# A change to a kernel

A Trainium2 kernel in Tile for eight cores. Each change is traced through the code before it is run; then its result is given, and at the end why.

## The inputs

From the reference program:

~~~python
kernel_name = 'mk_seq_preln_d1_jaxref_r4_332231'
_drawn_inputs = setup_float32
def setup_float32(seed: int=0):
    np.random.seed(seed)
    _w = jnp.asarray
    def _L0_attn_setup():
        import jax, jax.numpy as jnp
        import numpy as np
        B, S, QD = (2, 1024, 512)
        H, D = (32, 64)
        INNER = H * D
        key = jax.random.key(0)
        ks = jax.random.split(key, 6)
        scale = 1.0 / np.sqrt(QD)
        return {'hidden_states': jax.random.normal(ks[0], (B, S, QD), dtype=jnp.float32), 'Wq': jax.random.normal(ks[1], (QD, INNER), dtype=jnp.float32) * scale, 'Wk': jax.random.normal(ks[2], (QD, INNER), dtype=jnp.float32) * scale, 'Wv': jax.random.normal(ks[3], (QD, INNER), dtype=jnp.float32) * scale, 'Wo': jax.random.normal(ks[4], (INNER, QD), dtype=jnp.float32) * (1.0 / np.sqrt(INNER)), 'bo': jax.random.normal(ks[5], (QD,), dtype=jnp.float32) * 0.01}
    _L0_attn_in = _L0_attn_setup()
    def _L0_ffn_setup():
        import jax, jax.numpy as jnp
        import numpy as np
        E, TOP_K, D, H = (8, 2, 512, 352)
        B, S = (2, 512)
        key = jax.random.key(0)
        ks = jax.random.split(key, 8)
        x = jax.random.normal(ks[0], (B, S, D), dtype=jnp.float32)
        gate_w = jax.random.normal(ks[1], (E, D), dtype=jnp.float32) * (1.0 / np.sqrt(D))
        gate_b = jax.random.normal(ks[2], (E,), dtype=jnp.float32) * 0.01
        bias = jnp.zeros((E,), dtype=jnp.float32)
        w1 = jax.random.normal(ks[3], (E, H, D), dtype=jnp.float32) * (1.0 / np.sqrt(D))
        b1 = jax.random.normal(ks[4], (E, H), dtype=jnp.float32) * 0.01
        w2 = jax.random.normal(ks[5], (E, D, H), dtype=jnp.float32) * (1.0 / np.sqrt(H))
        b2 = jax.random.normal(ks[6], (E, D), dtype=jnp.float32) * 0.01
        return {'x': x, 'gate_w': gate_w, 'gate_b': gate_b, 'bias': bias, 'w1': w1, 'b1': b1, 'w2': w2, 'b2': b2}
    _L0_ffn_in = _L0_ffn_setup()
    _d = {'L0_attn_hidden_states': _L0_attn_in['hidden_states'], 'L0_attn_Wq': _L0_attn_in['Wq'], 'L0_attn_Wk': _L0_attn_in['Wk'], 'L0_attn_Wv': _L0_attn_in['Wv'], 'L0_attn_Wo': _L0_attn_in['Wo'], 'L0_attn_bo': _L0_attn_in['bo'], 'L0_ffn_gate_w': _L0_ffn_in['gate_w'], 'L0_ffn_gate_b': _L0_ffn_in['gate_b'], 'L0_ffn_bias': _L0_ffn_in['bias'], 'L0_ffn_w1': _L0_ffn_in['w1'], 'L0_ffn_b1': _L0_ffn_in['b1'], 'L0_ffn_w2': _L0_ffn_in['w2'], 'L0_ffn_b2': _L0_ffn_in['b2']}
    _x0 = _d['L0_attn_hidden_states']
    _d['L0_attn_hidden_states'] = jax.random.normal(jax.random.fold_in(jax.random.key(0), 1), (1, 2048, 512), dtype=_x0.dtype)
    del _x0
    return _d
def setup_float32(seed=0):
    import zlib
    import numpy as np
    out = dict(_drawn_inputs(seed))
    spreads = {'L0_ffn_bias': (0.0, 0.1)}
    factors = {'L0_ffn_b1': 8.0, 'L0_ffn_b2': 8.0}
    for name, (base, spread) in spreads.items():
        noise = np.random.default_rng([zlib.crc32(name.encode()), seed]).standard_normal(out[name].shape)
        drawn = base * np.exp(spread * noise) if base else spread * noise
        out[name] = jnp.asarray(drawn.astype(out[name].dtype))
    for name, factor in factors.items():
        out[name] = (out[name] * factor).astype(out[name].dtype)
    return out
def setup_inputs():
    return {k: jnp.asarray(v).astype(jnp.bfloat16) for k, v in setup_float32(0).items()}
~~~

## The kernel

This version passes the check below.

~~~python
from contextlib import ExitStack
from concourse import bass, mybir
from concourse.kernels.custom_comms.operand import get_peer_info
from concourse.libnrt import PhysicalAddress, logical_to_physical_core_id
F32 = mybir.dt.float32
BF16 = mybir.dt.bfloat16
U32 = mybir.dt.uint32
ALU = mybir.AluOpType
ACT = mybir.ActivationFunctionType
ENG = mybir.EngineType
CORES = ("core_a", "core_b", "hbm")
G = 2816
NT = 22
def first_of_chip(arm):
    rank = arm.logical % 8
    node = arm.node_id_4
    dst = PhysicalAddress.from_phys(logical_to_physical_core_id(arm.logical - rank, node), node)
    peer = get_peer_info(arm.pa, dst)
    mask, bits = 0, [b for b in range(16) if peer.peer_dma_mask >> b & 1][-8:]
    for b in bits:
        mask |= 1 << b
    assert len(bits) == 8
    return rank, dict(pid=peer.peer_pid, routing_id=peer.peer_routing_id, dma_engine_mask=mask)
def input_shard_spec():
    return {
        "L0_attn_hidden_states": (None, CORES, None),
        "L0_ffn_w1": (None, None, CORES),
        "L0_ffn_w2": (None, CORES, None),
    }
def kernel(tc, ins, outs):
    nc = tc.nc
    x_d = ins["L0_attn_hidden_states"]
    out_d = outs[0]
    def after(later, earlier, why):
        tc.add_manual_dep(later.ins, earlier.ins.name,
                          mybir.DependencyInfo(mybir.DependencyClass.Sync, mybir.DependencyReason.DATA), reason=why)
    def behind(later, earlier):
        tc.add_manual_dep(later.ins, earlier.ins.name,
                          mybir.DependencyInfo(mybir.DependencyClass.NoSync, mybir.DependencyReason.DATA),
                          reason="engine order")
    with ExitStack() as ctx:
        const = ctx.enter_context(tc.tile_pool(name="const", bufs=1))
        big = ctx.enter_context(tc.tile_pool(name="big", bufs=1))
        work = ctx.enter_context(tc.tile_pool(name="work", bufs=2))
        PS = bass.MemoryType.PSUM
        mm = ctx.enter_context(tc.tile_pool(name="mm", bufs=2, space=PS))
        nmp = ctx.enter_context(tc.tile_pool(name="nmp", bufs=2, space=PS))
        tpp = ctx.enter_context(tc.tile_pool(name="tpp", bufs=2, space=PS))
        dram = ctx.enter_context(tc.tile_pool(name="dram", bufs=1, space=bass.MemoryType.DRAM))
        ph1 = tc.alloc_tile_pool(name="ph1", bufs=1)
        kvr = [big.tile([128, 8, 65], BF16, name=f"kvr{g}") for g in range(2)]
        kvg = [big.tile([128, 8, 65], BF16, name=f"kvg{g}") for g in range(2)]
        w1a = big.tile([128, 4, G], BF16, name="w1a")
        w2a = big.tile([128, 8, NT, 64], BF16, name="w2a")
        OUT = ((0, 0, 512), (1, 0, 256), (1, 256, 256))
        og = [big.tile([128, 8, n], BF16, name=f"og{i}") for i, (_, _, n) in enumerate(OUT)]
        nc.scalar.preload_act_table_set("silu_and_others")
        warm = const.tile([128, 512], BF16, name="warm")
        warmed = nc.vector.memset(warm[:], 0.0)
        xs = [const.tile([128, 512], BF16, name=f"xs{t}") for t in range(2)]
        for t in range(2):
            nc.sync.dma_start(out=xs[t][:], in_=x_d[0, t * 128:(t + 1) * 128, :])
        w = {}
        def load_w2(e0, e1):
            for a in range(2):
                nc.sync.dma_start(out=w2s[64 * a:64 * a + 64, e0:e1, :],
                                  in_=ins["L0_ffn_w2"][4 * a + e0:4 * a + e1].rearrange("e d h -> d e h"))
        def load_w(nm, key, c, pool):
            tl = pool.tile([128, 4, 512], BF16, name=f"{nm}{c}")
            w[nm, c] = tl
            if c == 0 and pool is ph1:
                for k in (0, 2):
                    nc.sync.dma_start(
                        out=tl[:, k:k + 2, :],
                        in_=ins[key][k * 128:k * 128 + 256, 0:512].rearrange("(k p) n -> p k n", p=128))
                    if k == 0 and nm == "wk":
                        load_w2(0, 2)
                return None
            return nc.sync.dma_start(
                out=tl[:], in_=ins[key][:, c * 512:(c + 1) * 512].rearrange("(k p) n -> p k n", p=128))
        w1s = big.tile([128, 11, 2, 64], BF16, name="w1s")
        w2s = big.tile([128, 4, 352], BF16, name="w2s")
        load_w("wk", "L0_attn_Wk", 0, ph1)
        load_w("wv", "L0_attn_Wv", 0, ph1)
        last = None
        gw = const.tile([8, 512], BF16, name="gw")
        b1r = const.tile([128, 128], BF16, name="b1r")
        behind(nc.vector.memset(b1r[:], 0.0), warmed)
        bob = const.tile([128, 512], BF16, name="bob")
        gb2 = const.tile([128, 2, 8], BF16, name="gb2")
        for c in range(1, 4):
            load_w("wk", "L0_attn_Wk", c, ph1)
            if c == 1:
                load_w2(2, 4)
            if c == 2:
                for a in range(2):
                    nc.sync.dma_start(
                        out=w1s[:, :, a, :],
                        in_=ins["L0_ffn_w1"][4 * a:4 * a + 4].rearrange("e h d -> (e h) d").rearrange(
                            "(j p) d -> p j d", p=128))
            load_w("wv", "L0_attn_Wv", c, ph1)
            if c == 3:
                nc.sync.dma_start(out=gw[:], in_=ins["L0_ffn_gate_w"][:, :])
                nc.sync.dma_start(out=b1r[0:NT, :], in_=ins["L0_ffn_b1"][:, :].flatten().rearrange("(t p) -> t p", p=128))
                nc.sync.dma_start(out=bob[:], in_=ins["L0_attn_bo"][None, :].to_broadcast([128, 512]))
                nc.sync.dma_start(out=gb2[:, 0, :], in_=ins["L0_ffn_gate_b"][None, :].to_broadcast([128, 8]))
                nc.sync.dma_start(out=gb2[:, 1, :], in_=ins["L0_ffn_bias"][None, :].to_broadcast([128, 8]))
        for c in range(4):
            last = load_w("wq", "L0_attn_Wq", c, big)
        ident = const.tile([128, 128], BF16, name="ident")
        nc.gpsimd.memset(ident[:], 1.0)
        nc.gpsimd.affine_select(out=ident[:], in_=ident[:], pattern=[[1, 128]], base=0, channel_multiplier=-1,
                                compare_op=ALU.is_equal, fill=0.0)
        neghalf = const.tile([128, 1], F32, name="neghalf")
        nc.gpsimd.memset(neghalf[:], -0.5)
        half = const.tile([128, 1], F32, name="half")
        nc.gpsimd.memset(half[:], 0.5)
        def ln_stats(src):
            st = work.tile([128, 6], F32, name="st")
            mv = work.tile([128, 2], F32, name="mv")
            rs = work.tile([128, 2], F32, name="rs")
            nc.vector.bn_stats(out=st[:], in_=src)
            nc.vector.bn_aggr(out=mv[:], in_=st[:])
            nc.vector.tensor_scalar_add(rs[:, 1:2], mv[:, 1:2], 1e-5)
            nc.gpsimd.tensor_tensor(rs[:, 0:1], rs[:, 1:2], neghalf[:], ALU.pow)
            xc = work.tile([128, 4, 8, 16], F32, name="xc")
            nc.vector.tensor_scalar_sub(xc[:], src.rearrange("p (r k q) -> p k r q", r=8, k=4), mv[:, 0:1])
            return mv, rs, xc
        xnT = big.tile([128, 4, 256], BF16, name="xnT")
        xn = []
        rs1 = [const.tile([128, 1], F32, name=f"rs1{t}") for t in range(2)]
        clamp = [const.tile([128, 1], F32, name=f"clamp{t}") for t in range(2)]
        for t in range(2):
            junk = work.tile([128, 512], BF16, name="junk")
            mean = work.tile([128, 1], F32, name="mean")
            first = nc.vector.tensor_scalar(out=junk[:], in0=xs[t][:], scalar1=1.0 / 512, scalar2=None, op0=ALU.mult,
                                            op1=ALU.add, accum_out=mean[:])
            if t == 1:
                behind(first, centered)
            xn.append(work.tile([128, 512], BF16, name="xn"))
            centered = nc.vector.tensor_scalar_sub(xn[t][:], xs[t][:], mean[:, 0:1])
        vs, pows = [], []
        for t in range(2):
            st = work.tile([128, 6], F32, name="st")
            mv = work.tile([128, 2], F32, name="mv")
            behind(nc.vector.bn_stats(out=st[:], in_=xs[t][:]), centered)
            nc.vector.bn_aggr(out=mv[:], in_=st[:])
            vs.append(work.tile([128, 1], F32, name="v"))
            centered = nc.vector.tensor_scalar_add(vs[t][:], mv[:, 1:2], 1e-5)
            pows.append(nc.gpsimd.tensor_tensor(rs1[t][:], vs[t][:], neghalf[:], ALU.pow))
        for t in range(2):
            behind(nc.gpsimd.tensor_tensor(clamp[t][:], vs[t][:], half[:], ALU.pow), pows[1])
            nc.gpsimd.tensor_scalar_mul(clamp[t][:], clamp[t][:], 1e-6)
        K = [ph1.tile([128, 2048], BF16, name=f"K{t}") for t in range(2)]
        V = [ph1.tile([128, 16, 130], BF16, name=f"V{t}") for t in range(2)]
        for t in range(2):
            nc.gpsimd.memset(V[t][:].rearrange("p a (h e) -> p (a h) e", h=2)[:, :, 64:65], 1.0)
        sched = tc.manual_schedule(engines={ENG.PE})
        ctx.enter_context(sched)
        cc = ctx.enter_context(tc.collective(
            replica_groups=[list(range(8))],
            shared_outs=[kvr[0][:], kvr[1][:], kvg[0][:], kvg[1][:], w1a[:], w2a[:], *[o[:] for o in og]], sems=8))
        s_x0, s_x1, s_g1, s_w1, s_w2, *s_o = cc.sems
        ps = mm.tile([128, 512], F32, name="ps")
        for i in range(6):
            nc.tensor.matmul(ps[:], lhsT=warm[:, 0:128], rhs=warm[:], start=True, stop=True)
        def x_tr(t):
            tp = tpp.tile([128, 4, 128], BF16, name="tp")
            for k in range(4):
                nc.tensor.transpose(tp[:, k, :], xn[t][:, k * 128:(k + 1) * 128], ident[:])
            tok = slice(t * 128, t * 128 + 128)
            nc.scalar.copy(out=xnT[:, 0:2, tok], in_=tp[:, 0:2, :])
            return nc.scalar.copy(out=xnT[:, 2:4, tok], in_=tp[:, 2:4, :])
        pay = [big.tile([128, 8, 65], BF16, name=f"pay{g}") for g in range(2)]
        kvo = [big.tile([128, 65], BF16, name=f"kvo{g}") for g in range(2)]
        w2t = big.tile([128, NT, 64], BF16, name="w2t")
        w2sf = w2s[:].rearrange("p e h -> p (e h)")
        def proj_k(c):
            for t in range(2):
                if c < 2:
                    ps = nmp.tile([128, 512], F32, name="nm")
                else:
                    ps = mm.tile([128, 512], F32, name="ps")
                for k in range(4):
                    nc.tensor.matmul(ps[:], lhsT=xnT[:, k, t * 128:(t + 1) * 128], rhs=w["wk", c][:, k, :],
                                     start=k == 0, stop=k == 3)
                e = nc.scalar.activation(out=K[t][:, c * 512:(c + 1) * 512], in_=ps[:], func=ACT.Relu,
                                     scale=rs1[t][:, 0:1])
            return e
        def proj_v(c, gather=None):
            for t in range(2):
                ps = mm.tile([128, 512], F32, name="ps")
                for k in range(4):
                    nc.tensor.matmul(ps[:], lhsT=xnT[:, k, t * 128:(t + 1) * 128], rhs=w["wv", c][:, k, :],
                                     start=k == 0, stop=k == 3)
                e = nc.vector.tensor_scalar_mul(
                    V[t][:].rearrange("p a (h e) -> p (a h) e", h=2)[:, 8 * c:8 * c + 8, 0:64],
                    ps[:].rearrange("p (a e) -> p a e", a=8), rs1[t][:, 0:1])
                if gather is not None and t == 0:
                    n, _, red = gather(0)
                    behind(red, e)
                elif gather is not None:
                    behind(e, red)
            return gather and n
        def kvpairs(g):
            ps = nmp.tile([128, 2, 512], F32, name="nm")
            for c in range(2):
                for i in range(4):
                    p = 8 * g + 4 * c + i
                    for t in range(2):
                        for h in range(2):
                            nc.tensor.matmul(ps[64 * h:64 * h + 64, c, 65 * i:65 * i + 65],
                                             lhsT=K[t][:, p * 128 + 64 * h:p * 128 + 64 * h + 64],
                                             rhs=V[t][:, p, 65 * h:65 * h + 65], start=t == 0, stop=t == 1,
                                             tile_position=(0, 64 * h))
            nc.vector.tensor_copy(out=pay[g][:].rearrange("p (c a) e -> p c (a e)", c=2), in_=ps[:, :, 0:260])
        def kv_share(g):
            n = cc.remote_dma_broadcast_einops(kvr[g][:], pay[g][:], remote_sem=(s_x0, s_x1)[g],
                                               rearrange="R P S F -> S P R F")
            trig = cc.last_trigger
            if g:
                cc.wait_inc(s_x1, n_g0 + n, acquire=[kvg[0][:], kvr[1][:]])
            else:
                cc.wait_inc(s_x0, n, acquire=[kvr[0][:]])
            return trig
        def kv_gather(g):
            with nc.allow_low_precision("summed in fp32, then rounded to the matmul's bf16"):
                red = nc.vector.reduce_sum(out=kvo[g][:], in_=kvr[g][:].rearrange("p r c -> p c r"),
                                           axis=mybir.AxisListType.X)
            n = cc.remote_dma_broadcast_einops(kvg[g][:], kvo[g][:], remote_sem=(s_x1, s_g1)[g],
                                               repeat="R p c -> S p R c")
            last = cc.last_trigger
            if g:
                cc.wait_inc(s_g1, n, acquire=[kvg[1][:]])
            return n, last, red
        w1t = big.tile([128, 11, 128], BF16, name="w1t")
        HALVES = ((0, 6), (6, 11))
        W2_HALVES = ((0, 5), (5, 11))
        def w2_tr(b):
            lo, hi = W2_HALVES[b]
            if b:
                tp = tpp.tile([128, 6, 128], BF16, name="tp")
            else:
                tp = mm.tile([128, 6, 128], BF16, name="ps")
            for j in range(lo, hi):
                nc.tensor.transpose(tp[:, j - lo, :], w2sf[:, j * 128:(j + 1) * 128], ident[:])
            return tp
        def w2_copy(b, tp):
            lo, hi = W2_HALVES[b]
            return nc.scalar.copy(out=w2t[:].rearrange("p (a j) d -> p j a d", a=2)[:, lo:hi, :, :],
                           in_=tp[:, 0:hi - lo, :].rearrange("p j (a d) -> p j a d", a=2))
        def w1_tr(b):
            lo, hi = HALVES[b]
            tp = tpp.tile([128, 6, 128], BF16, name="tp")
            for j in range(lo, hi):
                nc.tensor.transpose(tp[:, j - lo, :], w1s[:, j, :, :].rearrange("p a d -> p (a d)"), ident[:])
            nc.vector.tensor_copy(out=w1t[:, lo:hi, :], in_=tp[:, 0:hi - lo, :])
        x_tr(0)
        last_x = x_tr(1)
        behind(w2_copy(0, w2_tr(0)), last_x)
        proj_k(0)
        proj_v(0)
        proj_k(1)
        proj_v(1)
        proj_k(2)
        kvpairs(0)
        share0 = kv_share(0)
        proj_v(2)
        proj_k(3)
        n_g0 = proj_v(3, kv_gather)
        n1 = 0
        def send_w1(kk, dep=None):
            a, k = divmod(kk, 4)
            n = cc.remote_dma_broadcast_einops(
                w1a[:, k, a * 1408:a * 1408 + 1408],
                w1t[16 * kk:16 * kk + 16, :, :].rearrange("p j c -> p (j c)"), remote_sem=s_w1,
                repeat="R p c -> S (R p) c")
            if dep is not None:
                after(cc.last_trigger, dep, "behind the loads")
            return n
        iota8 = const.tile([128, 8], F32, name="iota8")
        nc.gpsimd.iota(iota8[:], pattern=[[1, 8]], base=0, channel_multiplier=0, allow_small_or_imprecise_dtypes=True)
        xb = [const.tile([128, 512], F32, name=f"xb{t}") for t in range(2)]
        for t in range(2):
            behind(nc.gpsimd.tensor_add(xb[t][:], xs[t][:], bob[:]), share0)
        gb = const.tile([128, 8], F32, name="gb")
        nc.gpsimd.tensor_add(gb[:], gb2[:, 0, :], gb2[:, 1, :])
        gwp = const.tile([128, 4, 8, 16], BF16, name="gwp")
        nc.gpsimd.memset(gwp[:], 0.0)
        behind(nc.gpsimd.tensor_copy(out=gwp[0:8], in_=gw[:].rearrange("e (r k q) -> e k r q", r=8, k=4)), share0)
        cT = [const.tile([128, 128], BF16, name=f"cT{t}") for t in range(2)]
        cbl = [const.tile([128, 128], BF16, name=f"cbl{t}") for t in range(2)]
        for t in range(2):
            nc.gpsimd.memset(cbl[t][:], 0.0)
        gwT = const.tile([128, 4, 8], BF16, name="gwT")
        b1T = const.tile([128, NT], F32, name="b1T")
        def small_tr():
            tp = tpp.tile([128, 4 * 8 + NT], F32, name="tp")
            for k in range(4):
                nc.tensor.matmul(tp[:, 8 * k:8 * k + 8], lhsT=gwp[:, k, :, :].rearrange("e r q -> e (r q)"),
                                 rhs=ident[:, 0:8], start=True, stop=True)
            nc.tensor.matmul(tp[:, 32:32 + NT], lhsT=b1r[:], rhs=ident[:, 0:NT], start=True, stop=True)
            nc.vector.tensor_copy(out=gwT[:].rearrange("p a b -> p (a b)"), in_=tp[:, 0:32])
            nc.vector.tensor_copy(out=b1T[:], in_=tp[:, 32:32 + NT])
        qT = big.tile([128, 16, 256], BF16, name="qT")
        def qproj(j, between=lambda: None):
            ps = mm.tile([128, 2, 256], F32, name="ps")
            for i in range(2):
                if i:
                    between()
                p = 2 * j + i
                for k in range(4):
                    nc.tensor.matmul(ps[:, i, :], lhsT=w["wq", p // 4][:, k, (p % 4) * 128:(p % 4 + 1) * 128],
                                     rhs=xnT[:, k, :], start=k == 0, stop=k == 3)
            nc.scalar.activation(out=qT[:, 2 * j:2 * j + 2, :], in_=ps[:], func=ACT.Relu)
        qproj(0)
        kvpairs(1)
        ph1.release()
        ph2 = ctx.enter_context(tc.tile_pool(name="ph2", bufs=1, reuse_waits="tile"))
        wo = []
        for c in range(4):
            wo.append(big.tile([128, 4, 512], BF16, name=f"wo{c}"))
        def load_wo(c, dep=None):
            d = nc.sync.dma_start(
                out=wo[c][:],
                in_=ins["L0_attn_Wo"][c * 512:(c + 1) * 512, :].rearrange("(k p) n -> p k n", p=128))
            if dep is not None:
                after(d, dep, "behind the exchange")
            return d
        load_wo(0, kv_share(1))
        w1_tr(0)
        qproj(1)
        w1_tr(1)
        qproj(2)
        small_tr()
        n1 = send_w1(0)
        _, x2t, red = kv_gather(1)
        for c in range(1, 4):
            d = load_wo(c, x2t)
        for kk in range(1, 3):
            n1 += send_w1(kk)
        for kk in range(3, 8):
            n1 += send_w1(kk, d)
        cc.wait_inc(s_w1, n1, acquire=[w1a[:]])
        qproj(3)
        aT = [ph2.tile([128, 16, 128], BF16, name=f"aT{t}") for t in range(2)]
        aN = [ph2.tile([128, 16, 2, 64], BF16, name=f"aN{t}") for t in range(2)]
        def attn(*slots, first=None):
            ps = nmp.tile([128, 2, 512], F32, name="nm")
            i = 0
            for t, p0, n in slots:
                for p in range(p0, p0 + n):
                    for h in range(2):
                        nc.tensor.matmul(ps[:, h, 65 * i:65 * i + 65],
                                         lhsT=qT[64 * h:64 * h + 64, p, t * 128:(t + 1) * 128],
                                         rhs=kvg[p // 8][64 * h:64 * h + 64, p % 8, :], start=True, stop=True,
                                         tile_position=(64 * h, 0))
                    i += 1
            rc = work.tile([128, 2, 7], F32, name="rc")
            pv = ps[:, :, 0:65 * i].rearrange("p h (a e) -> p h a e", e=65)
            a = 0
            for t, p0, n in slots:
                e = nc.vector.tensor_scalar_max(rc[:, :, a:a + n], pv[:, :, a:a + n, 64], clamp[t][:, 0:1])
                a += n
            if first is not None:
                behind(e, first)
            nc.vector.reciprocal(rc[:, :, 0:i], rc[:, :, 0:i])
            a = 0
            for t, p0, n in slots:
                nc.vector.tensor_mul(aN[t][:, p0:p0 + n, :, :].rearrange("p a h e -> p h a e"),
                                     pv[:, :, a:a + n, 0:64],
                                     rc[:, :, a:a + n].unsqueeze(3).to_broadcast([128, 2, n, 64]))
                a += n
        def attn_tr(t, b):
            tp = tpp.tile([128, 8, 128], BF16, name="tp")
            for i in range(8):
                nc.tensor.transpose(tp[:, i, :], aN[t][:, b * 8 + i, :, :].rearrange("p h e -> p (h e)"), ident[:])
            for i, j in ((0, 2), (2, 4), (4, 8)):
                nc.scalar.copy(out=aT[t][:, b * 8 + i:b * 8 + j, :], in_=tp[:, i:j, :])
        x2 = [ph2.tile([128, 512], F32, name=f"x2{t}") for t in range(2)]
        xT = ph2.tile([128, 4, 2, 128], BF16, name="xT")
        xTl = ph2.tile([128, 4, 2, 128], BF16, name="xTl")
        cb = [ph2.tile([128, 8, 128], BF16, name=f"cb{t}") for t in range(2)]
        hs = ph2.tile([128, NT, 2, 128], BF16, name="hs")
        hw = ph2.tile([128, NT, 2, 128], BF16, name="hw")
        acc = {}
        def wo_mm(t, lo, hi):
            if lo == 0:
                acc[t] = mm.tile([128, 512], F32, name="ps")
            for p in range(lo, hi):
                nc.tensor.matmul(acc[t][:], lhsT=aT[t][:, p, :], rhs=wo[p // 4][:, p % 4, :],
                                 start=p == 0, stop=p == 15)
        hilo = {}
        gate = {}
        b2g = [[ph2.tile([128, 512], BF16, name=f"b2g{t}{j}") for j in range(2)] for t in range(2)]
        def ln2(t):
            nc.vector.tensor_add(x2[t][:], acc[t][:], xb[t][:])
            mv, rs, xc = ln_stats(x2[t][:])
            hi = work.tile([128, 4, 8, 16], BF16, name="hi")
            lo = work.tile([128, 4, 8, 16], BF16, name="lo")
            nc.vector.tensor_scalar_mul(hi[:], xc[:], rs[:, 0:1])
            nc.vector.scalar_tensor_tensor(out=lo[:], in0=xc[:], scalar=rs[:, 0:1], in1=hi[:], op0=ALU.mult,
                                           op1=ALU.subtract)
            hilo[t] = hi, lo
        def ln2_tr(t, which):
            src, dst = hilo[t][which], (xT, xTl)[which]
            tp = tpp.tile([128, 4, 128], BF16, name="tp")
            for k in range(4):
                nc.tensor.transpose(tp[:, k, :], src[:, k, :, :].rearrange("p r q -> p (r q)"), ident[:])
            if t == 0 and which == 0:
                nc.scalar.copy(out=dst[:, :, t, :], in_=tp[:])
            else:
                nc.vector.tensor_copy(out=dst[:, :, t, :], in_=tp[:])
        def score(t):
            sps = tpp.tile([128, 8], F32, name="tp")
            n = 0
            for src in (xT, xTl):
                for k in range(4):
                    nc.tensor.matmul(sps[:], lhsT=src[:, k, t, :], rhs=gwT[:, k, :], start=n == 0, stop=n == 7)
                    n += 1
            sc = work.tile([128, 8], F32, name="sc")
            nc.vector.tensor_add(sc[:], sps[:], gb[:])
            m8 = work.tile([128, 8], F32, name="m8")
            ix = work.tile([128, 8], U32, name="ix")
            ixf = work.tile([128, 2], F32, name="ixf")
            nc.vector.max(out=m8[:], in_=sc[:])
            df = work.tile([128, 1], F32, name="df")
            nc.vector.tensor_sub(df[:], m8[:, 0:1], m8[:, 1:2])
            nc.vector.max_index(out=ix[:], in_max=m8[:], in_values=sc[:])
            for j in range(2):
                nc.gpsimd.indirect_dma_start(b2g[t][j][:], None, ins["L0_ffn_b2"][:, :],
                                             bass.IndirectOffsetOnAxis(ap=ix[:, j:j + 1], axis=0))
            nc.vector.tensor_copy(out=ixf[:], in_=ix[:, 0:2])
            th = work.tile([128, 1], F32, name="th")
            nc.scalar.activation(out=th[:], in_=df[:], func=ACT.Tanh, scale=0.5)
            pp = work.tile([128, 2], F32, name="pp")
            nc.vector.tensor_scalar(out=pp[:, 0:1], in0=th[:], scalar1=0.5, scalar2=0.5, op0=ALU.mult, op1=ALU.add)
            nc.vector.tensor_scalar(out=pp[:, 1:2], in0=th[:], scalar1=-0.5, scalar2=0.5, op0=ALU.mult, op1=ALU.add)
            c1 = work.tile([128, 8], F32, name="c1")
            c2 = work.tile([128, 8], F32, name="c2")
            nc.vector.tensor_scalar(out=c1[:], in0=iota8[:], scalar1=ixf[:, 0:1], scalar2=pp[:, 0:1],
                                    op0=ALU.is_equal, op1=ALU.mult)
            nc.vector.tensor_scalar(out=c2[:], in0=iota8[:], scalar1=ixf[:, 1:2], scalar2=pp[:, 1:2],
                                    op0=ALU.is_equal, op1=ALU.mult)
            gate[t] = pp, nc.vector.tensor_add(cbl[t][:, 0:8], c1[:], c2[:])
        def add_b2(t, earlier):
            for j in range(2):
                behind(nc.vector.scalar_tensor_tensor(out=x2[t][:], in0=b2g[t][j][:], scalar=gate[t][0][:, j:j + 1],
                                                      in1=x2[t][:], op0=ALU.mult, op1=ALU.add), earlier)
        def comb_t(t):
            tp = tpp.tile([128, 128], BF16, name="tp")
            nc.tensor.transpose(tp[:], cbl[t][:], ident[:])
            nc.vector.tensor_copy(out=cT[t][:], in_=tp[:])
            cd = dram.tile([8, 128], BF16, name=f"cd{t}")
            nc.sync.dma_start(out=cd[:], in_=cT[t][0:8, :])
            nc.sync.dma_start(out=cb[t][:].rearrange("p e c -> p (e c)"),
                              in_=cd[:].rearrange("e c -> (e c)")[None, :].to_broadcast([128, 1024]))
        def s1(t, b):
            lo, hi = 4 * b, min(NT, 4 * b + 4)
            if b % 3 == 2:
                ps = nmp.tile([128, 4, 128], F32, name="nm")
            else:
                ps = mm.tile([128, 4, 128], F32, name="ps")
            for tt in range(lo, hi):
                for k in range(4):
                    nc.tensor.matmul(ps[:, tt - lo, :], lhsT=w1a[:, k, tt * 128:(tt + 1) * 128], rhs=xT[:, k, t, :],
                                     start=k == 0, stop=k == 3)
            for tt in range(lo, hi):
                nc.scalar.activation(out=hs[:, tt, t, :], in_=ps[:, tt - lo, :], func=ACT.Silu,
                                     bias=b1T[:, tt:tt + 1])
        def weigh(t):
            for tt in range(NT):
                e0, e1 = (tt * 128) // 352, (tt * 128 + 127) // 352
                last = nc.vector.tensor_mul(hw[:, tt, t, :], hs[:, tt, t, :], cb[t][:, e1, :])
                if e0 != e1:
                    a = e1 * 352 - tt * 128
                    last = nc.vector.tensor_mul(hw[0:a, tt, t, :], hs[0:a, tt, t, :], cb[t][0:a, e0, :])
            return last
        def s2(t, r0, r1):
            n = r1 - r0
            ps = nmp.tile([128, 2, 512], F32, name="nm")
            o = ps[:, 0, 0:64 * n]
            for tt in range(NT):
                nc.tensor.matmul(o.rearrange("p (r d) -> p r d", r=n), lhsT=hw[:, tt, t, :],
                                 rhs=w2a[:, r0:r1, tt, :], start=tt == 0, stop=tt == NT - 1)
            i = t + (t and r0 // 4)
            out = og[i][:, 0, 64 * r0 - OUT[i][1]:64 * r1 - OUT[i][1]]
            nc.vector.tensor_add(out, o, x2[t][:, 64 * r0:64 * r1])
        def emit(*pieces):
            for arm in tc.SwitchCoreId([ENG.Pool, ENG.SP], n=256):
                rank, route = first_of_chip(arm)
                for i, c0, c1 in pieces:
                    t, o0, n = OUT[i]
                    if rank:
                        cc.remote_dma(og[i][:, rank, c0:c1], og[i][:, 0, c0:c1], remote_sem=s_o[i], **route)
                    elif c1 == n:
                        cc.wait_inc(s_o[i], 56 * sum(p[0] == i for p in pieces), acquire=[og[i][:]])
                        nc.sync.dma_start(
                            out=out_d[0, :, o0:o0 + n].rearrange("(r t p) d -> t p r d", r=8, t=2)[t], in_=og[i][:])
        attn((0, 0, 6), first=red)
        attn((1, 0, 6))
        qproj(4)
        qproj(5)
        qproj(6, lambda: (attn((0, 6, 4)), attn((1, 6, 4))))
        qproj(7)
        attn_tr(0, 0)
        w2_copy(1, w2_tr(1))
        attn((0, 10, 6))
        attn((1, 10, 6))
        wo_mm(0, 0, 4)
        attn_tr(1, 0)
        n2 = cc.remote_dma_broadcast_einops(
            w2a[:].rearrange("p r a b -> p r (a b)"), w2t[:].rearrange("p a b -> p (a b)"), remote_sem=s_w2,
            repeat="R p c -> S p R c")
        cc.wait_inc(s_w2, n2, acquire=[w2a[:]])
        wo_mm(0, 4, 7)
        attn_tr(0, 1)
        attn_tr(1, 1)
        wo_mm(0, 7, 16)
        ln2(0)
        wo_mm(1, 0, 13)
        ln2_tr(0, 0)
        wo_mm(1, 13, 15)
        ln2_tr(0, 1)
        wo_mm(1, 15, 16)
        s1(0, 0)
        score(0)
        ln2(1)
        s1(0, 1)
        s1(0, 2)
        s1(0, 3)
        ln2_tr(1, 0)
        s1(0, 4)
        ln2_tr(1, 1)
        comb_t(0)
        s1(0, 5)
        score(1)
        s1(1, 0)
        s1(1, 1)
        s1(1, 2)
        comb_t(1)
        add_b2(0, gate[1][1])
        weigh(0)
        s1(1, 3)
        s1(1, 4)
        s1(1, 5)
        s2(0, 0, 4)
        s2(0, 4, 8)
        add_b2(1, weigh(1))
        s2(1, 0, 4)
        s2(1, 4, 7)
        s2(1, 7, 8)
        emit((0, 0, 256), (0, 256, 512), (1, 0, 256), (2, 0, 192), (2, 192, 256))
~~~

## The check

Each version is built for the chip and then run in the instruction-level simulator with its race detector on. The run must end, and the outputs must be finite and agree with the reference within bounds. A version can fail by a data race, a semaphore race, a deadlock, NaN or inf, wrong values, a read of memory that it has not written, or a refusal by the build. The simulator fills memory that was never written with NaN and refuses most reads of bytes that still belong to an earlier tile. Tile gives a tile its slot at its first write; tiles of one tag take their slots in the order in which the code first writes them, while other ready work may be reordered; a deadlock over slots is found when the kernel is built. The race detector takes semaphore waits and drains, with what follows from them, as order. Queue order serves between TensorE's matmuls and transposes, except in the row-tile case below; on another engine it does not order a compute instruction's write after an earlier compute instruction's read, whatever the distance. It also counts as data races, when nothing orders them, two engines on one PSUM bank and 32-partition quadrant, reads included; two matmuls from different row tiles of one tiling mode into one bank and quadrant; and two Pool instructions in which different Q7 cores both read or both write the same 16 partitions, the cores being counted from each operand's start partition. A wait on an engine's compute instruction covers its earlier compute instructions. Most reads of SBUF or PSUM bytes last written under another tensor's name are refused, padding included.

## Change 1, to the kernel above

~~~diff
--- before.py
+++ after.py
@@ -49,7 +49,8 @@
         dram = ctx.enter_context(tc.tile_pool(name="dram", bufs=1, space=bass.MemoryType.DRAM))
         ph1 = tc.alloc_tile_pool(name="ph1", bufs=1)
         kvr = [big.tile([128, 8, 65], BF16, name=f"kvr{g}") for g in range(2)]
-        kvg = [big.tile([128, 8, 65], BF16, name=f"kvg{g}") for g in range(2)]
+        zg = [big.tile([128, 8, 2], BF16, name=f"zg{g}") for g in range(2)]
+        mg = [big.tile([128, 8, 512], BF16, name=f"mg{g}") for g in range(2)]
         w1a = big.tile([128, 4, G], BF16, name="w1a")
         w2a = big.tile([128, 8, NT, 64], BF16, name="w2a")
         OUT = ((0, 0, 512), (1, 0, 256), (1, 256, 256))
@@ -82,7 +83,6 @@
         w2s = big.tile([128, 4, 352], BF16, name="w2s")
         load_w("wk", "L0_attn_Wk", 0, ph1)
         load_w("wv", "L0_attn_Wv", 0, ph1)
-        last = None
         gw = const.tile([8, 512], BF16, name="gw")
         b1r = const.tile([128, 128], BF16, name="b1r")
         behind(nc.vector.memset(b1r[:], 0.0), warmed)
@@ -105,8 +105,12 @@
                 nc.sync.dma_start(out=bob[:], in_=ins["L0_attn_bo"][None, :].to_broadcast([128, 512]))
                 nc.sync.dma_start(out=gb2[:, 0, :], in_=ins["L0_ffn_gate_b"][None, :].to_broadcast([128, 8]))
                 nc.sync.dma_start(out=gb2[:, 1, :], in_=ins["L0_ffn_bias"][None, :].to_broadcast([128, 8]))
+        wom = big.tile([128, 2, 512], BF16, name="wom")
+        pid = nc.sync.partition_id()
+        for g in range(2):
+            nc.sync.dma_start(out=wom[:, g, :], in_=ins["L0_attn_Wo"][bass.ds(pid * 128 + 1024 * g, 128), :])
         for c in range(4):
-            last = load_w("wq", "L0_attn_Wq", c, big)
+            load_w("wq", "L0_attn_Wq", c, big)
         ident = const.tile([128, 128], BF16, name="ident")
         nc.gpsimd.memset(ident[:], 1.0)
         nc.gpsimd.affine_select(out=ident[:], in_=ident[:], pattern=[[1, 128]], base=0, channel_multiplier=-1,
@@ -115,6 +119,20 @@
         nc.gpsimd.memset(neghalf[:], -0.5)
         half = const.tile([128, 1], F32, name="half")
         nc.gpsimd.memset(half[:], 0.5)
+        hmask = const.tile([128, 2], BF16, name="hmask")
+        nc.gpsimd.memset(hmask[:], 0.0)
+        nc.gpsimd.memset(hmask[0:64, 0:1], 1.0)
+        nc.gpsimd.memset(hmask[64:128, 1:2], 1.0)
+        sel = const.tile([128, 8, 128], BF16, name="sel")
+        nc.gpsimd.memset(sel[:], 1.0)
+        s64 = sel[:].rearrange("r p c -> r (p c)")
+        nc.gpsimd.affine_select(out=s64, in_=s64, pattern=[[1, 1024]], base=0, channel_multiplier=-64,
+                                compare_op=ALU.is_ge, fill=0.0)
+        nc.gpsimd.affine_select(out=s64, in_=s64, pattern=[[-1, 1024]], base=63, channel_multiplier=64,
+                                compare_op=ALU.is_ge, fill=0.0)
+        rb = [const.tile([128, 2, 128], BF16, name=f"rb{g}") for g in range(2)]
+        for g in range(2):
+            nc.gpsimd.memset(rb[g][:], 0.0)
         def ln_stats(src):
             st = work.tile([128, 6], F32, name="st")
             mv = work.tile([128, 2], F32, name="mv")
@@ -159,8 +177,8 @@
         ctx.enter_context(sched)
         cc = ctx.enter_context(tc.collective(
             replica_groups=[list(range(8))],
-            shared_outs=[kvr[0][:], kvr[1][:], kvg[0][:], kvg[1][:], w1a[:], w2a[:], *[o[:] for o in og]], sems=8))
-        s_x0, s_x1, s_g1, s_w1, s_w2, *s_o = cc.sems
+            shared_outs=[kvr[0][:], kvr[1][:], zg[0][:], zg[1][:], mg[0][:], mg[1][:], w1a[:], w2a[:], *[o[:] for o in og]], sems=9))
+        s_x0, s_x1, s_g1, s_m1, s_w1, s_w2, *s_o = cc.sems
         ps = mm.tile([128, 512], F32, name="ps")
         for i in range(6):
             nc.tensor.matmul(ps[:], lhsT=warm[:, 0:128], rhs=warm[:], start=True, stop=True)
@@ -219,20 +237,40 @@
                                                rearrange="R P S F -> S P R F")
             trig = cc.last_trigger
             if g:
-                cc.wait_inc(s_x1, n_g0 + n, acquire=[kvg[0][:], kvr[1][:]])
+                cc.wait_inc(s_x1, n_g0 + n, acquire=[zg[0][:], kvr[1][:]])
             else:
                 cc.wait_inc(s_x0, n, acquire=[kvr[0][:]])
             return trig
+        zb = [big.tile([128, 2], BF16, name=f"zb{g}") for g in range(2)]
+        kvd = [big.tile([128, 2, 64], BF16, name=f"kvd{g}") for g in range(2)]
+        kvt = [big.tile([128, 128], BF16, name=f"kvt{g}") for g in range(2)]
+        mo = [big.tile([128, 512], BF16, name=f"mo{g}") for g in range(2)]
         def kv_gather(g):
             with nc.allow_low_precision("summed in fp32, then rounded to the matmul's bf16"):
                 red = nc.vector.reduce_sum(out=kvo[g][:], in_=kvr[g][:].rearrange("p r c -> p c r"),
                                            axis=mybir.AxisListType.X)
-            n = cc.remote_dma_broadcast_einops(kvg[g][:], kvo[g][:], remote_sem=(s_x1, s_g1)[g],
+            z = nc.vector.tensor_mul(zb[g][:], kvo[g][:, 64:65].to_broadcast([128, 2]), hmask[:])
+            n = cc.remote_dma_broadcast_einops(zg[g][:], zb[g][:], remote_sem=(s_x1, s_g1)[g],
                                                repeat="R p c -> S p R c")
             last = cc.last_trigger
+            d = nc.vector.tensor_mul(kvd[g][:], kvo[g][:, 0:64].unsqueeze(1).to_broadcast([128, 2, 64]),
+                                     hmask[:].unsqueeze(2).to_broadcast([128, 2, 64]))
             if g:
-                cc.wait_inc(s_g1, n, acquire=[kvg[1][:]])
-            return n, last, red
+                cc.wait_inc(s_g1, n_m0 + n, acquire=[mg[0][:], zg[1][:]])
+            return n, last, d
+        def kv_tr(g):
+            tp = tpp.tile([128, 128], BF16, name="tp")
+            nc.tensor.transpose(tp[:], kvd[g][:].rearrange("p h e -> p (h e)"), ident[:])
+            nc.vector.tensor_copy(out=kvt[g][:], in_=tp[:])
+        def kv_wo(g):
+            ps = mm.tile([128, 512], F32, name="ps")
+            nc.tensor.matmul(ps[:], lhsT=kvt[g][:], rhs=wom[:, g, :], start=True, stop=True)
+            nc.scalar.copy(out=mo[g][:], in_=ps[:])
+            n = cc.remote_dma_broadcast_einops(mg[g][:], mo[g][:], remote_sem=(s_g1, s_m1)[g],
+                                               repeat="R p c -> S p R c")
+            if g:
+                cc.wait_inc(s_m1, n, acquire=[mg[1][:]])
+            return n
         w1t = big.tile([128, 11, 128], BF16, name="w1t")
         HALVES = ((0, 6), (6, 11))
         W2_HALVES = ((0, 5), (5, 11))
@@ -317,66 +355,44 @@
         kvpairs(1)
         ph1.release()
         ph2 = ctx.enter_context(tc.tile_pool(name="ph2", bufs=1, reuse_waits="tile"))
-        wo = []
-        for c in range(4):
-            wo.append(big.tile([128, 4, 512], BF16, name=f"wo{c}"))
-        def load_wo(c, dep=None):
-            d = nc.sync.dma_start(
-                out=wo[c][:],
-                in_=ins["L0_attn_Wo"][c * 512:(c + 1) * 512, :].rearrange("(k p) n -> p k n", p=128))
-            if dep is not None:
-                after(d, dep, "behind the exchange")
-            return d
-        load_wo(0, kv_share(1))
+        kv_share(1)
         w1_tr(0)
+        kv_tr(0)
         qproj(1)
+        n_m0 = kv_wo(0)
         w1_tr(1)
         qproj(2)
         small_tr()
-        n1 = send_w1(0)
-        _, x2t, red = kv_gather(1)
-        for c in range(1, 4):
-            d = load_wo(c, x2t)
-        for kk in range(1, 3):
+        kv_gather(1)
+        n1 = 0
+        for kk in range(3):
             n1 += send_w1(kk)
-        for kk in range(3, 8):
-            n1 += send_w1(kk, d)
-        cc.wait_inc(s_w1, n1, acquire=[w1a[:]])
-        qproj(3)
-        aT = [ph2.tile([128, 16, 128], BF16, name=f"aT{t}") for t in range(2)]
-        aN = [ph2.tile([128, 16, 2, 64], BF16, name=f"aN{t}") for t in range(2)]
-        def attn(*slots, first=None):
-            ps = nmp.tile([128, 2, 512], F32, name="nm")
-            i = 0
-            for t, p0, n in slots:
-                for p in range(p0, p0 + n):
-                    for h in range(2):
-                        nc.tensor.matmul(ps[:, h, 65 * i:65 * i + 65],
-                                         lhsT=qT[64 * h:64 * h + 64, p, t * 128:(t + 1) * 128],
-                                         rhs=kvg[p // 8][64 * h:64 * h + 64, p % 8, :], start=True, stop=True,
-                                         tile_position=(64 * h, 0))
-                    i += 1
-            rc = work.tile([128, 2, 7], F32, name="rc")
-            pv = ps[:, :, 0:65 * i].rearrange("p h (a e) -> p h a e", e=65)
-            a = 0
-            for t, p0, n in slots:
-                e = nc.vector.tensor_scalar_max(rc[:, :, a:a + n], pv[:, :, a:a + n, 64], clamp[t][:, 0:1])
-                a += n
-            if first is not None:
-                behind(e, first)
-            nc.vector.reciprocal(rc[:, :, 0:i], rc[:, :, 0:i])
-            a = 0
-            for t, p0, n in slots:
-                nc.vector.tensor_mul(aN[t][:, p0:p0 + n, :, :].rearrange("p a h e -> p h a e"),
-                                     pv[:, :, a:a + n, 0:64],
-                                     rc[:, :, a:a + n].unsqueeze(3).to_broadcast([128, 2, n, 64]))
-                a += n
-        def attn_tr(t, b):
-            tp = tpp.tile([128, 8, 128], BF16, name="tp")
-            for i in range(8):
-                nc.tensor.transpose(tp[:, i, :], aN[t][:, b * 8 + i, :, :].rearrange("p h e -> p (h e)"), ident[:])
-            for i, j in ((0, 2), (2, 4), (4, 8)):
-                nc.scalar.copy(out=aT[t][:, b * 8 + i:b * 8 + j, :], in_=tp[:, i:j, :])
+        qn = ph2.tile([128, 16, 2, 128], BF16, name="qn")
+        rT = [ph2.tile([128, 2, 128], BF16, name=f"rT{g}") for g in range(2)]
+        def den(g):
+            ps = tpp.tile([128, 2, 8, 2], F32, name="tp")
+            for t in range(2):
+                for p in range(8):
+                    nc.tensor.matmul(ps[:, t, p, :], lhsT=qT[:, 8 * g + p, t * 128:(t + 1) * 128],
+                                     rhs=zg[g][:, p, :], start=True, stop=True)
+            r32 = work.tile([128, 2, 8, 2], F32, name="r32")
+            for t in range(2):
+                nc.vector.tensor_scalar_max(r32[:, t], ps[:, t], clamp[t][:, 0:1])
+            with nc.allow_low_precision("a factor of a bf16 matmul operand"):
+                nc.vector.reciprocal(rb[g][:, :, 0:16], r32[:].rearrange("p t a h -> p t (a h)"))
+        def den_tr(g):
+            tp = tpp.tile([128, 2, 128], BF16, name="tp")
+            for t in range(2):
+                nc.tensor.transpose(tp[:, t, :], rb[g][:, t, :], ident[:])
+            nc.vector.tensor_copy(out=rT[g][:], in_=tp[:])
+        def spread(p0):
+            ps = nmp.tile([128, 4, 2, 128], F32, name="nm")
+            for p in range(p0, p0 + 4):
+                nc.tensor.matmul(ps[:, p - p0, :, :], lhsT=sel[:, p % 8, :], rhs=rT[p // 8][:], start=True, stop=True)
+            for i in (0, 2):
+                nc.vector.tensor_mul(qn[:, p0 + i:p0 + i + 2, :, :],
+                                     qT[:, p0 + i:p0 + i + 2, :].rearrange("p a (t c) -> p a t c", t=2),
+                                     ps[:, i:i + 2, :, :])
         x2 = [ph2.tile([128, 512], F32, name=f"x2{t}") for t in range(2)]
         xT = ph2.tile([128, 4, 2, 128], BF16, name="xT")
         xTl = ph2.tile([128, 4, 2, 128], BF16, name="xTl")
@@ -388,7 +404,7 @@
             if lo == 0:
                 acc[t] = mm.tile([128, 512], F32, name="ps")
             for p in range(lo, hi):
-                nc.tensor.matmul(acc[t][:], lhsT=aT[t][:, p, :], rhs=wo[p // 4][:, p % 4, :],
+                nc.tensor.matmul(acc[t][:], lhsT=qn[:, p, t, :], rhs=mg[p // 8][:, p % 8, :],
                                  start=p == 0, stop=p == 15)
         hilo = {}
         gate = {}
@@ -497,28 +513,33 @@
                         cc.wait_inc(s_o[i], 56 * sum(p[0] == i for p in pieces), acquire=[og[i][:]])
                         nc.sync.dma_start(
                             out=out_d[0, :, o0:o0 + n].rearrange("(r t p) d -> t p r d", r=8, t=2)[t], in_=og[i][:])
-        attn((0, 0, 6), first=red)
-        attn((1, 0, 6))
-        qproj(4)
-        qproj(5)
-        qproj(6, lambda: (attn((0, 6, 4)), attn((1, 6, 4))))
+        kv_tr(1)
+        qproj(4, lambda: den(0))
+        kv_wo(1)
+        for kk in range(3, 8):
+            n1 += send_w1(kk)
+        cc.wait_inc(s_w1, n1, acquire=[w1a[:]])
+        qproj(5, lambda: den_tr(0))
+        spread(0)
+        qproj(6)
+        spread(4)
         qproj(7)
-        attn_tr(0, 0)
         w2_copy(1, w2_tr(1))
-        attn((0, 10, 6))
-        attn((1, 10, 6))
-        wo_mm(0, 0, 4)
-        attn_tr(1, 0)
         n2 = cc.remote_dma_broadcast_einops(
             w2a[:].rearrange("p r a b -> p r (a b)"), w2t[:].rearrange("p a b -> p (a b)"), remote_sem=s_w2,
             repeat="R p c -> S p R c")
         cc.wait_inc(s_w2, n2, acquire=[w2a[:]])
-        wo_mm(0, 4, 7)
-        attn_tr(0, 1)
-        attn_tr(1, 1)
-        wo_mm(0, 7, 16)
+        wo_mm(0, 0, 4)
+        den(1)
+        wo_mm(0, 4, 8)
+        den_tr(1)
+        wo_mm(1, 0, 1)
+        spread(8)
+        spread(12)
+        wo_mm(1, 1, 4)
+        wo_mm(0, 8, 16)
         ln2(0)
-        wo_mm(1, 0, 13)
+        wo_mm(1, 4, 13)
         ln2_tr(0, 0)
         wo_mm(1, 13, 15)
         ln2_tr(0, 1)
~~~

### Trace

1. The diff, hunk by hunk.
   - Buffers: `kvg` is replaced by `zg` [128,8,2] and `mg` [128,8,512].
   - `last = None` goes.
   - `wom` [128,2,512] is loaded through `pid`.
   - Pool builds `hmask`, `sel` and `rb`.
   - The collective takes `zg`, `mg` and `sems=9`, with a new `s_m1`.
   - `kv_gather` forms `zb` and `kvd`; `kv_tr` and `kv_wo` are new (tags "tp" and "ps").
   - Setup of phase 2: `wo`, `load_wo`, `attn`, `attn_tr`, `aT` and `aN` go; `den`, `den_tr`, `spread`, `qn` and `rT` come. The calls between `kvpairs(1)` and the definitions are rewritten.
   - `wo_mm` reads `qn` and `mg`.
   - The main call list is rewritten.

2. Algebra. `kvo` holds 64 value columns and one key sum for one pair, with partitions 64h+d. `kvd` is masked block-diagonal, so its transpose `kvt` has rows (h e) and columns (h d). `lhsT=kvt[g][:]` with `rhs=wom[:, g, :]` gives blockdiag(KV) times Wo rows of that pair. Rank r owns pair 8g+r, whose Wo rows start at 1024g+128r. The slice `bass.ds(pid * 128 + 1024 * g, 128)` gives the same, provided `partition_id()` is the rank; no printed line states that.

3. `sel`. The flat index is f = 128p+c. The first select keeps f ≥ 64r and the second keeps f ≤ 64r+63. Row 0 keeps pair 0, columns 0–63; row 1 keeps columns 64–127; row 15 keeps 960–1023; row 16 would need f ≥ 1024 and is all zero. `rb[g][:, :, 0:16]` is ordered (a h), so row 2a+h after the transpose matches `sel[:, p % 8, :]`. Columns 16–127 of `rb` are zero from the Pool memset. The selection is right.

4. Semaphores. The unpacking is six names plus three `s_o`, which makes nine. `s_x1` is waited for at `n_g0 + n`, the `zg[0]` broadcast plus share 1. `s_g1` is waited for at `n_m0 + n`, the `mg[0]` broadcast plus `zg[1]`. `n_m0 = kv_wo(0)` stands before `kv_gather(1)`, so the name is bound. `s_m1` carries only `mg[1]`. Each wait asks for the full total of its broadcasts, so no partial count can satisfy it.

5. PSUM. `mm` holds 2 banks, `nmp` 2×2 and `tpp` 2, eight in all. `spread` writes [128,4,2,128] fp32, 4096 bytes, two banks. Each matmul writes 256 columns, so p0 and p0+1 share a bank and the next two use the other. The DVE reads `ps[:, 0:2]` and then `ps[:, 2:4]`, one bank each. Every matmul there is a single start/stop group on its own columns, so the clearing of written-bits costs nothing. `den` has 32 matmuls of two columns, also single groups.

6. Slots of tag "ps". `kv_wo(1)` falls between `qproj(4)` and `qproj(5)`. `acc[0]` is first written at `wo_mm(0, 0, 4)` and `acc[1]` at `wo_mm(1, 0, 1)`. No other "ps" tile is first written until `s1(0, 0)`, which follows `ln2(0)`, the last reader of `acc[0]`. No slot cycle appears.

7. `proj_v(3, kv_gather)` now receives `d`, the `kvd` product, as `red`. `behind(red, e)` puts it after the first V copy, and the second V copy goes after it. `reduce_sum` depends on `kvr[0]`, which depends on earlier work of every core. No cycle follows.

8. Pool neighbours. Do `nc.gpsimd.memset(hmask[64:128, 1:2], 1.0)` and its neighbours collide? With cores counted from the start partition, core 0 writes partitions 64–79, while in the full memset of `hmask` and in the following memset of `sel`, core 4 writes them. The Trainium skill's GPSIMD page says consecutive Pool instructions are no barrier between Q7 cores. The overlap with `hmask[:]` is a tracked write-after-write. The one with `sel` has different bytes and no tracked dependency, so whether the detector counts it rests on reading its rule by partition alone. This stays a possible B.

9. Who writes each part of `qT` before it is read? `qproj(j)` writes `qT[:, 2 * j:2 * j + 2, :]`, so eight calls, j = 0 to 7, are needed for 16 pairs. The old text had `qproj(0)`, 1, 2, then `qproj(3)` after the `s_w1` wait, then 4 to 7. The rewritten hunk deletes `qproj(3)` along with that wait. The wait returns after `kv_wo(1)`. The calls left are `qproj(0)`, `qproj(1)`, `qproj(2)`, `qproj(4, lambda: den(0))`, `qproj(5, lambda: den_tr(0))`, `qproj(6)` and `qproj(7)`. No added line contains `qproj(3)`, and the 44 lines the hunk header promises are all accounted for without it.

10. Consequence. `qT[:, 6:8, :]` has no writer. `qT` is a `big` tile of its own name with `bufs=1`, so nothing else has filled those bytes under that name. The first reader is `den(0)`: with g = 0 its loop p = 0..7 takes `lhsT=qT[:, 8 * g + p, t * 128:(t + 1) * 128]`. Trips p = 0 to 5 read written pairs; p = 6 and p = 7 read pairs that were never written, for t = 0 already. `den(0)` runs inside `qproj(4)`, whose own output is pairs 8 and 9, so it does not help. `spread(4)` would later read pairs 6 and 7 again and put them in `qn`, which `wo_mm` multiplies by `mg[0]`.

11. Form of the failure. The memory holds the NaN fill, so `ps[:, 0, 6, :]` would be NaN, and `qn` for pairs 6 and 7 too, poisoning the whole contraction. The root event is the read of unwritten bytes; NaN is its sequel if the read itself is not refused.

12. Ranking. The missing `qproj(3)` is certain on every schedule. The Pool overlap of step 8 is only possible. The forecast is a failure by a read of never-written memory at `den(0)`, with NaN on the way as the nearest alternative label.

Verdict before the run: it reads memory that it has not written, or goes out of bounds (chance of passing: 2 in 100).

### Result

The version read memory that it had not written, or went out of bounds.

~~~text
concourse.bass_interp.WorkerFailure: Worker process crashed during simulation: 5 (exit code 1)
Worker 5 raised RuntimeError: Attempt to read data for sbuf tensor qT_444 (id: 92) accessed memory that's uninitialized
~~~

## Trying a fix

Steps 9 and 10 of the trace hold. The message's `qT_444`, read on worker 5, is the tile `qT`, whose pairs 6 and 7 lost their only writer, `qproj(3)`. The repair restores that call ahead of `den(0)`; before `kv_tr(1)` the other projections keep their order.

~~~diff
--- before.py
+++ after.py
@@ -514,4 +514,5 @@
                         nc.sync.dma_start(
                             out=out_d[0, :, o0:o0 + n].rearrange("(r t p) d -> t p r d", r=8, t=2)[t], in_=og[i][:])
+        qproj(3)
         kv_tr(1)
         qproj(4, lambda: den(0))
~~~

All eight projections now write `qT`, and `den(0)` and `spread(4)` find pairs 6 and 7 filled. The added "ps" tile is read by one activation and freed before `kv_wo(1)` needs its slot, so no slot cycle is expected. The main remaining risk is the Pool memset of `hmask[64:128, 1:2]` beside full-height memsets, where different Q7 cores write the same partitions; the first fault may have hidden that race. Chance of passing: 64 in 100.

The patched version passed the check.

The run confirms that restoring `qproj(3)` cures the fault: pairs 6 and 7 of `qT` are written before `den(0)`, and no slot deadlock arose; it was not run on a chip. The Pool race that the forecast weighed was not reported, although the `hmask` lines are unchanged; that does not prove them safe. The patch gives up no part of the change.

## Why change 1 failed

The deciding rule is the simulator's: most reads of bytes that were never written are refused, as the message shows for `qT`. Before the change, `qproj(3)` stood after `cc.wait_inc(s_w1, n1, acquire=[w1a[:]])` and filled its slice ahead of the readers.

The message does not name the instruction; `den(0)` at p = 6 is the likely one, being the first such read in the code's order.

A chip would be harmed too (not run): the code would feed leftover SBUF bytes as queries into the denominators and, through `qn`, into `wo_mm` for both token tiles.

The trace in hindsight. The forecast before the run was right. Steps 9 and 10 decided it: the count of `qproj` calls, then the first reader.

Step 8 left the overlap with `sel` open as a possible collision, and its count of the cores is right. The check states its rule by partitions and says nothing of bytes, so the doubt was fair. The patched version keeps these Pool lines and passed, so the detector reported no race there; the printed text does not show why.

Step 5 miscounts: one call of `den` issues 2 × 8 = 16 matmuls of two columns, and 32 is the total of both calls. Nothing turned on it.

Step 2 rested on `partition_id()` being the rank, which no printed line states; the patched version keeps that load and passed, which supports it in the simulator.

To carry over. When a rewrite deletes a block and reissues its calls in a new order, list the calls of each helper that fills one slice of a shared tile and check that the slices written ahead of each reader still cover every index that it takes.
